# A change to a kernel

A Trainium2 kernel in raw Bass. Each change is traced through the code before it is run; then its result is given, and at the end why.

## The inputs

From the reference program:

~~~python
kernel_name = 'mk_lm_tower_d1_tok_ids1024_r4_ac8eb6'
~~~

The reference program's inputs, by name, type and shape:

~~~text
x: int32 [2, 2048]
L0_tok_emb: float32 [8000, 256]
L0_tok_wq: float32 [256, 256]
L0_tok_bq: float32 [256]
L0_tok_wk: float32 [256, 256]
L0_tok_bk: float32 [256]
L0_tok_wv: float32 [256, 256]
L0_tok_bv: float32 [256]
L0_tok_wo: float32 [256, 256]
L0_tok_bo: float32 [256]
L0_attn_f_in_w: float32 [1024, 256]
L0_attn_f_conv_w: float32 [512, 4]
L0_attn_f_conv_b: float32 [512]
L0_attn_f_xproj_w: float32 [48, 512]
L0_attn_f_dt_w: float32 [512, 16]
L0_attn_f_dt_b: float32 [512]
L0_attn_f_A_log: float32 [512, 16]
L0_attn_f_D: float32 [512]
L0_attn_f_out_w: float32 [256, 512]
L0_attn_b_in_w: float32 [1024, 256]
L0_attn_b_conv_w: float32 [512, 4]
L0_attn_b_conv_b: float32 [512]
L0_attn_b_xproj_w: float32 [48, 512]
L0_attn_b_dt_w: float32 [512, 16]
L0_attn_b_dt_b: float32 [512]
L0_attn_b_A_log: float32 [512, 16]
L0_attn_b_D: float32 [512]
L0_attn_b_out_w: float32 [256, 512]
L0_ffn_U1: float32 [256, 64]
L0_ffn_V1: float32 [64, 1024]
L0_ffn_b1: float32 [1024]
L0_ffn_U2: float32 [1024, 64]
L0_ffn_V2: float32 [64, 256]
L0_ffn_b2: float32 [256]
~~~

## The kernel

This version passes the check below. Parts that the changes do not touch are left out, as marked.

~~~python
import concourse.bass as bass
from concourse import mybir
from contextlib import ExitStack, contextmanager
import numpy as np
FP32 = mybir.dt.float32
BF16 = mybir.dt.bfloat16
I32 = mybir.dt.int32
U32 = mybir.dt.uint32
ALU = mybir.AluOpType
ACT = mybir.ActivationFunctionType
AX = mybir.AxisListType
P = 128
B, S, D = 2, 2048, 256
T = B * S
VOCAB = 8000
H, DK = 16, 16
HG = 4
G = B * H // HG
PARTS = 3
Q_PART = [0, 0, 1, 1, 0, 2, 1]
K_PART = [0, 1, 0, 1, 2, 0, 2]
KQ = DK * len(Q_PART)
KQM = KQ + PARTS
CH = 512
NC = S // CH
NT = S // P
KD = D // P
VW = 32
LN_EPS = 1e-5
DI, DS, DC, R = 512, 16, 4, 16
ND = DI // P
TC = 1024
X_B, X_C, X_DT = 0, 32, 64
X_BC = (X_B, X_C)
XPW = X_DT + R
FF, RK = 1024, 64
TWO_BF16_ONES = float(np.array([0x3F803F80], np.uint32).view(np.float32)[0])
ONE = 1
@contextmanager
def semaphores(nc):
    taken = []
    def sem(name, start=ONE):
        taken.append(nc.alloc_semaphore(name=name))
        if start:
            nc.sync.sem_inc(taken[-1], start)
        return taken[-1]
    yield sem
    nc.clear_and_free_semaphores(taken)
    nc.all_engine_barrier()
def identity(pool, tile, cleared, done):
    pool.memset(tile, 0.0).then_inc(cleared, 1)
    pool.wait_ge(cleared, ONE + 1)
    pool.affine_select(out=tile, in_=tile, compare_op=ALU.not_equal, fill=1.0, base=0,
                       pattern=[[-1, tile.shape[1]]], channel_multiplier=1).then_inc(done, 1)
def embed_and_project(nc, sem, x, emb, weights, biases, q_scr, k_scr, v_all):
    with ExitStack() as ctx:
        def sb(name, shape, dt):
            return ctx.enter_context(nc.sbuf_tensor(name, shape, dt))
        def pb(name, shape, dt):
            return ctx.enter_context(nc.psum_tensor(name, shape, dt))
        ident = sb("p_ident", [P, P], FP32)
# ... lines 62 to 69 left out
        rows = sb("p_rows", [P, 2, 4, D], FP32)
# ... lines 71 to 73 left out
        parts = [sb(f"p_parts{n}", [P, 2, PARTS, KD, CH], BF16) for n in "qk"]
# ... lines 75 to 78 left out
        w_in = sem("w_in")
        cleared, ident_ok = sem("p_cleared"), sem("p_ident_ok")
# ... lines 81 to 90 left out
        stored = [[sem(f"{n}_stored{p}") for p in range(2)] for n in "qk"]
# ... lines 92 to 96 left out
        with nc.Block() as block:
            @block.sync
            def _(sp):
                sp.dma_start(ids_i[:, :], x.rearrange("b (n p) -> (b n) p", p=P)).then_inc(ids_in, 16)
                for w, src in zip(w_sb, weights):
                    sp.dma_start(w[:, :, :], src.rearrange("(k p) n -> p k n", p=P)).then_inc(w_in, 16)
                for bc, src in zip(b_col, biases):
                    sp.dma_start(bc[:, :], src.rearrange("(k p) -> p k", p=P),
                                 allow_slow_non_contiguous=True).then_inc(w_in, 16)
                sp.dma_start(bv_row[:, :], biases[2].partition_broadcast(P)).then_inc(w_in, 16)
                for b, c, n, buf in chunks(sp):
                    for a, scr in enumerate((q_scr, k_scr)):
                        sp.wait_ge(parts_ok[a], ONE + n + 1)
                        for i in range(PARTS):
                            dst = scr[i, bass.ds(b, 1), :, bass.ds(c * CH, CH)].rearrange("b (k p) s -> p (b k) s", p=P)
                            sp.dma_start(dst, parts[a][:, buf, i]).then_inc(stored[a][buf], 16)
                for a in range(2):
                    for buf in range(2):
                        sp.wait_ge(stored[a][buf], ONE + 16 * PARTS * B * NC // 2)
            @block.gpsimd
            def _(pool):
                identity(nc.gpsimd, ident[:, :], cleared, ident_ok)
                for b, c, n, buf in chunks(pool):
                    pool.wait_ge(rows_free, ONE + n + 1)
                    pool.wait_ge(ids_ok, ONE + 1)
                    nc.gpsimd.tensor_copy(ids_c[:, buf], ids_t[:, bass.ds(n * 4, 4)]).then_inc(ids_copied, 1)
                    pool.wait_ge(ids_copied, ONE + n + 1)
                    pool.nop(nofuse=True)
                    for t in range(4):
                        nc.gpsimd.indirect_dma_start(
                            rows[:, buf, t], None, emb,
                            bass.IndirectOffsetOnAxis(ids_c[:, buf, t:t + 1], 0)).then_inc(rows_in[buf], 16)
            @block.tensor
            def _(pe):
# ... lines 131 to 162 left out
            def _(act):
                act.wait_ge(w_in, ONE + 96)
                for b, c, n, buf in chunks(act):
                    act.wait_ge(ht_ps, ONE + n + 1)
                    nc.scalar.activation(hT[:, buf], ps_t[:, :, :], ACT.Copy).then_inc(ht_ok, 1)
                    for a in range(2):
                        act.wait_ge(mm_done[a], ONE + n + 1)
                        act.wait_ge(parts_ok[a], ONE + n)
                        for m in range(KD):
                            nc.scalar.activation(full[a][:, m], ps_qk[a][:, m], ACT.Identity,
                                                 bias=b_col[a][:, m:m + 1]).then_inc(full_ok[a], 1)
            @block.vector
            def _(dve):
# ... lines 176 to 185 left out
                dve.wait_ge(w_in, ONE + 96)
                for b, c, n, buf in chunks(dve):
                    for a in range(2):
                        dve.wait_ge(full_ok[a], ONE + KD * n + KD)
                        dve.wait_ge(stored[a][buf], ONE + (n - buf) * 8 * PARTS)
                        part = [parts[a][:, buf, i] for i in range(PARTS)]
                        done = (n * 2 + a) * 3
                        nc.vector.tensor_copy(part[0], full[a][:, :, :]).then_inc(step, 1)
                        dve.wait_ge(step, ONE + done + 1)
                        nc.vector.tensor_tensor(rest[:, :, :], full[a][:, :, :], part[0], ALU.subtract).then_inc(step, 1)
                        dve.wait_ge(step, ONE + done + 2)
                        nc.vector.tensor_copy(part[1], rest[:, :, :]).then_inc(step, 1)
                        dve.wait_ge(step, ONE + done + 3)
                        nc.vector.tensor_tensor(part[2], rest[:, :, :], part[1], ALU.subtract).then_inc(parts_ok[a], 1)
                        dve.wait_ge(parts_ok[a], ONE + n + 1)
                    dve.wait_ge(v_mm, ONE + n + 1)
                    for g in range(H // HG):
                        cols = slice(g * HG * DK, (g + 1) * HG * DK)
                        last = nc.vector.tensor_tensor(
                            v_all[:, bass.ds(b, 1), g, bass.ds(c * 4, 4)].rearrange("p b t d -> p (b t) d"),
# ... lines 206 to 212 stand in the diff
        def pb(name, shape, dt):
            return ctx.enter_context(nc.psum_tensor(name, shape, dt))
        k_st = sb("a_k", [P, 2, HG, S], BF16)
        q_st = sb("a_q", [P, 2, NC, HG, CH], BF16)
        v_st = sb("a_v", [P, 2, NT, HG, VW], FP32)
        probs = sb("a_probs", [P, 2, HG, CH], FP32)
        o_sb = sb("a_o", [P, 2, CH], FP32)
        ident = sb("a_ident", [P, P], BF16)
        NM = HG * NC
        mx = sb("a_mx", [P, NM, NC], FP32)
        neg = sb("a_neg", [P, NM], FP32)
        neg_rest = sb("a_neg_rest", [P, NM], FP32)
        neg_parts = sb("a_neg_parts", [P, PARTS, NM], BF16)
        neg_rows = sb("a_neg_rows", [PARTS * NM, P], BF16)
# ... lines 227 to 233 stand in the diff
        v_staged = sem("v_staged")
        scored = sem("scored")
        exped = sem("exped")
# ... lines 237 to 244 left out
        BLK = NM * NC
# ... lines 246 to 253 left out
        def groups(eng, body):
            with eng.Fori(0, (G - 2) // 2) as i:
                for buf in range(2):
                    body(i * 2 + buf, buf, False)
            body(G - 2, 0, False)
            body(G - 1, 1, True)
# ... lines 260 to 270 stand in the diff
                                    sp.dma_start(dst[:, h], rows).then_inc(loaded[buf][h], 16)
                                else:
                                    sp.dma_start(dst[:, :, h], rows.rearrange("d (c s) -> d c s", s=CH)
                                                 ).then_inc(loaded[buf][h], 16)
                def store_neg(m, buf, c):
                    sp.wait_ge(neg_t, ONE + m + 1)
                    for i in range(PARTS):
                        dst = q_st[KQ + i:KQ + i + 1, buf, bass.ds(c, 1)].rearrange("a c h (s n) -> a (c h s) n", n=P)
# ... lines 279 to 286 stand in the diff
                def body(g, buf, last):
                    with sp.Fori(1, NC) as c:
                        store_neg(g * NC + c, buf, c)
                    if not last:
                        store_neg(g * NC + NC, 1 - buf, 0)
                        if not (isinstance(g, int) and g == G - 2):
                            sp.wait_ge(scored, ONE + (g + 1) * NC * NT * 2)
                            load(g + 2, buf)
                groups(sp, body)
            @block.gpsimd
            def _(pool):
                nc.gpsimd.memset(v_st[:, :, :, :, :], 0.0).then_inc(consts, 1)
                pool.wait_ge(consts, ONE + 1)
                nc.gpsimd.memset(v_st[:, :, :, :, DK:DK + 1], 1.0).then_inc(consts, 1)
# ... lines 301 to 306 stand in the diff
                        v_st[:, buf, :, :, 0:DK],
                        v_all.rearrange("p b g t (h d) -> p (b g) t h d", d=DK)[:, bass.ds(g, 1)]
# ... lines 309 to 334 left out
            def _(pe):
                def max_blocks(m, buf, c, first, end, loads=None):
                    for i in range(first, end):
                        h, st, tc = i // 16, i // 4 % 4, i % 4
                        if i % 16 == 0 and loads is not None:
                            pe.wait_ge(loaded[buf][h], ONE + loads)
                        before = item(i) - 3
                        if before == NEG:
                            pe.wait_ge(neg_t, ONE + m)
                        elif before > NEG:
                            pe.wait_ge(m_maxed, ONE + m * BLK + before + 2)
                        elif before >= 0:
                            pe.wait_ge(m_maxed, ONE + m * BLK + before + 3)
                        else:
                            pe.wait_ge(m_maxed, ONE + m * BLK + (1, 2, 0)[i])
                        nc.tensor.matmul(bank(i), q_st[0:KQ, buf, bass.ds(c, 1), h, st * P:(st + 1) * P].rearrange("p c n -> p (c n)"),
                                         k_st[0:KQ, buf, h, tc * CH:(tc + 1) * CH],
                                         start=True, stop=True).then_inc(m_scored, 1)
# ... lines 353 to 363 left out
                def chunk(g, buf, c, first, m_buf, m_c, with_neg):
# ... lines 365 to 373 left out
                    for t in range(NT):
                        maximum()
                        for half in range(2):
                            pe.wait_ge(exped, ONE + e * NT * 2 + t * 2 + half + 1)
# ... lines 378 to 385 left out
                        if with_neg and t == 3:
                            if m_buf is None:
                                transpose_neg(e + 1, G * NC * BLK + 2)
                            else:
                                transpose_neg(e + 1, (e + AHEAD) * BLK + NEG)
                        maximum()
                        if t > 0 or not first:
                            pe.wait_ge(exped, ONE + e * NT * 2 + t * 2 + 2)
                            if t == 1:
                                pe.wait_ge(o_copied, ONE + e)
# ... lines 396 to 405 stand in the diff
                    chunk(g, buf, 0, True, buf, AHEAD, True)
                    with pe.Fori(1, NC - AHEAD) as c:
# ... lines 408 to 419 left out
            def _(act):
                def copy_neg(m):
                    act.wait_ge(neg_ps, ONE + m + 1)
                    act.wait_ge(neg_in, ONE + 16 * PARTS * m)
                    nc.scalar.activation(neg_rows[:, :], ps_n, ACT.Copy).then_inc(neg_t, 1)
                def copy_out(g, c, e):
                    act.wait_ge(pv_done, ONE + NT * e)
                    act.wait_ge(o_stored, ONE + 16 * HG * (e - 1))
                    nc.scalar.activation(o_sb[:, 0], ps_o[:, :], ACT.Copy).then_inc(o_copied, 1)
# ... lines 429 to 432 left out
                def chunk(g, c, first, with_neg):
                    e = g * NC + c
                    for t in range(NT):
# ... lines 436 to 439 left out
                        for half in range(2):
                            act.wait_ge(scored, ONE + e * NT * 2 + t * 2 + half + 1)
                            nc.scalar.activation(probs[:, t % 2, 2 * half:2 * half + 2], ps_s[half][:, :, :], ACT.Exp,
                                                 scale=float(DK) ** -0.5).then_inc(exped, 1)
# ... lines 444 to 449 stand in the diff
                    with act.Fori(1, NC - 1 if last else NC) as c:
                        chunk(g, c, False, True)
                    if last:
                        chunk(g, NC - 1, False, False)
# ... lines 454 to 459 stand in the diff
                    for i in range(BLK):
                        dve.wait_ge(m_scored, ONE + m * BLK + i + 1)
                        if i == 0:
                            dve.wait_ge(neg_ok, ONE + m)
                        nc.vector.reduce_max(mx[:, i // NC, i % NC:i % NC + 1], bank(i), AX.X).then_inc(m_maxed, 1)
                    dve.wait_ge(m_maxed, ONE + m * BLK + BLK + 2)
                    dve.wait_ge(neg_split, ONE + m)
                    nc.vector.reduce_max(neg[:, :], mx[:, :, :], AX.X, negate=True).then_inc(neg_ok, 1)
                for buf in range(2):
                    nc.vector.memset(k_st[96:128, buf].rearrange("p h s -> p (h s)").bitcast(FP32),
                                     TWO_BF16_ONES).then_inc(ones_ok, 1)
# ... lines 471 to 543 stand in the diff
        last = nc.vector.bn_stats(stats[:, t], h[:, t])
    last.then_inc(step, 1)
    dve.wait_ge(step, ONE + 2 * n + 1)
    dve.nop(nofuse=True)
    for t in range(4):
        last = nc.vector.bn_aggr(mv[:, t], stats[:, t])
# ... lines 550 to 554 left out
        last = nc.vector.tensor_scalar(xn[:, t], h[:, t], mv[:, t, 0:1], rstd[:, t:t + 1], ALU.subtract, ALU.mult)
# ... lines 556 to 565 left out
        for buf in (1, 0):
# ... lines 567 to 572 left out
def attention_out(nc, sem, o_scr, inv_scr, wo, bo, h_scr, xn_scr):
    with ExitStack() as ctx:
        def sb(name, shape, dt):
            return ctx.enter_context(nc.sbuf_tensor(name, shape, dt))
        def pb(name, shape, dt):
            return ctx.enter_context(nc.psum_tensor(name, shape, dt))
        ident = sb("o_ident", [P, P], FP32)
# ... lines 580 to 594 left out
        w_in, cleared, ident_ok = sem("o_w_in"), sem("o_cleared"), sem("o_ident_ok")
# ... lines 596 to 602 left out
        with nc.Block() as block:
            @block.sync
            def _(sp):
                rows = B * H
# ... lines 607 to 615 left out
                heads = P // DK
                for b, c, n, buf in batch_chunks(sp):
                    sp.wait_ge(on_ok, ONE + n - buf)
                    for m in range(KD):
                        src = o_scr.rearrange("(b g) h r s -> b (g h) r s", b=B)[bass.ds(b, 1), m * heads:(m + 1) * heads, :,
                                                                               bass.ds(c * CH, CH)]
                        src = src.rearrange("b h r s -> (b h) r s")
                        sp.dma_start(o_in[:, buf, m], src[:, 0:DK]).then_inc(in_ok[buf], 16)
                        scale = inv_scr.rearrange("(b h) s -> b h s", b=B)[bass.ds(b, 1), m * heads:(m + 1) * heads,
# ... lines 625 to 628 left out
            def _(pool):
                identity(nc.gpsimd, ident[:, :], cleared, ident_ok)
                nc.gpsimd.memset(eps[:, :], LN_EPS).then_inc(eps_ok, 1)
            @block.tensor
            def _(pe):
# ... lines 634 to 653 left out
            def _(act):
                act.wait_ge(eps_ok, ONE + 1)
                for b, c, n, buf in batch_chunks(act):
                    act.wait_ge(mv_ok, ONE + n + 1)
                    nc.scalar.activation(std[:, :], mv[:, :, 1], ACT.Sqrt, bias=eps[:, :]).then_inc(std_ok, 1)
                    act.wait_ge(t_ps, ONE + n + 1)
                    act.wait_ge(x_stored[buf], ONE + (n - buf) * 8)
                    nc.scalar.activation(xt[:, buf], ps_t[:, buf], ACT.Copy).then_inc(t_ok, 1)
                    act.dma_start(h_scr[bass.ds(n * 4, 4)].rearrange("t p d -> p t d"), h[:, buf]).then_inc(h_stored[buf], 16)
                    act.wait_ge(t_ok, ONE + n + 1)
                    act.dma_start(xn_scr[bass.ds(b, 1), :, bass.ds(c * CH, CH)].rearrange("b (k p) s -> p (b k) s", p=P),
                                  xt[:, buf]).then_inc(x_stored[buf], 16)
                for buf in range(2):
                    act.wait_ge(h_stored[buf], ONE + 16 * B * NC // 2)
                    act.wait_ge(x_stored[buf], ONE + 16 * B * NC // 2)
            @block.vector
            def _(dve):
                def scale(n, buf):
                    dve.wait_ge(in_ok[buf], ONE + (n - buf) * 32 + 64)
                    dve.wait_ge(h_ps, ONE + n - buf)
                    nc.vector.tensor_tensor(o_n[:, buf], o_in[:, buf], inv[:, buf], ALU.mult).then_inc(on_ok, 1)
                def norm(n, buf):
                    dve.wait_ge(h_ps, ONE + n + 1)
                    dve.wait_ge(h_stored[buf], ONE + (n - buf) * 8)
                    nc.vector.tensor_tensor(h[:, buf], ps_h[:, buf], bias[:, None, :].to_broadcast([P, 4, D]),
                                            ALU.add).then_inc(h_ok, 1)
                    dve.wait_ge(h_ok, ONE + n + 1)
                    dve.wait_ge(t_ps, ONE + n - buf)
                    normalize(nc, dve, h[:, buf], stats, mv, std[:, :], rstd[:, :], xn[:, buf], (step, mv_ok, std_ok, xn_ok), n)
                dve.wait_ge(sums_in, ONE + 16 * NC)
                nc.vector.reciprocal(sums[:, :], sums[:, :]).then_inc(inv_ok, 1)
                dve.wait_ge(w_in, ONE + 32)
                in_steps(dve, scale, norm)
def mamba(nc, sem, tag, backward, w, win_scr, xp_scr, dtw_scr, xn_scr, y_scr):
    with ExitStack() as ctx:
        def sb(name, shape, dt):
            return ctx.enter_context(nc.sbuf_tensor(tag + name, shape, dt))
        def pb(name, shape, dt):
            return ctx.enter_context(nc.psum_tensor(tag + name, shape, dt))
        def sem_(name):
            return sem(tag + name)
        win = sb("win", [P, KD, 2 * DI], FP32)
        xc = sb("xc", [P, ND, S], FP32)
        zs = sb("zs", [P, ND, S], FP32)
        delta = sb("delta", [P, ND, S], FP32)
        du = sb("du", [P, ND, S], FP32)
        bc_parts = sb("bc_parts", [PARTS * DS, 2, S], BF16)
        sel = sb("sel", [PARTS * DS, DS, P], BF16)
        ident = sb("ident", [P, P], FP32)
        wxp = sb("wxp", [P, ND, XPW], FP32)
# ... lines 704 to 710 stand in the diff
        PAD = DC - 1
        XH = S + PAD + 1
        words = KD * S + 2 * XH + 2 * CH + 2 * PARTS * CH // 2 + CH
        stage = sb("stage", [P, max(words, 12 * TC)], FP32)
        at = 0
        def carve(shape):
            nonlocal at
            size = 1
            for s in shape:
# ... lines 720 to 725 left out
            return view.rearrange(f"p ({' '.join(names)}) -> p {' '.join(names)}", **dict(zip(names, shape)))
# ... lines 727 to 732 left out
        bc = carve([4, TC]).rearrange("p (n i) s -> p n i s", i=2)
        da = carve([4, TC])
        hs = carve([4, TC])
        ps_y = pb("ps_y", [P, 2, TC], FP32)
# ... lines 737 to 744 stand in the diff
        xp_ps, dt_ok, part1, rest_ok = sem_("xp_ps"), sem_("dt_ok"), sem_("part1"), sem_("rest_ok")
        part2, part3 = sem_("part2"), sem_("part3")
        bc_in = [sem_("bc_in0"), sem_("bc_in1")]
        dl_ps, dl_abs, dl_relu = sem_("dl_ps"), sem_("dl_abs"), sem_("dl_relu")
        dl_exp, dl_log, dl_sum, du_ok = sem_("dl_exp"), sem_("dl_log"), sem_("dl_sum"), sem_("du_ok")
        bc_ps = [sem_("b_ps"), sem_("c_ps")]
        bc_ok = [sem_("b_ok"), sem_("c_ok")]
        acur_ok, da_ok, h_ok = sem_("acur_ok"), sem_("da_ok"), sem_("h_ok")
        u_ok = sem_("u_ok")
        g_ok = sem_("g_ok")
        summed = sem_("summed")
        y_ok = sem_("y_ok")
        carry_ok, diag_ok, stored = sem_("carry_ok"), sem_("diag_ok"), sem_("stored")
        NCP = ND // 2
        NTC = S // TC
# ... lines 760 to 763 left out
        UPS = 2 * ND * NC
        def when(tc):
            return (NTC - 1) - tc if backward else tc
        def pairs(eng, body):
            def of_batch(b):
                with eng.Fori(0, NCP) as dp:
                    body(b * NCP + dp, dp)
            return of_batch
        def span(tile, dp, i, tc):
            return tile[:, bass.ds(dp * 2 + i, 1), when(tc) * TC:(when(tc) + 1) * TC].rearrange("p a s -> p (a s)")
# ... lines 774 to 785 stand in the diff
                    for p, c in enumerate(ORDER):
                        sp.wait_ge(part3, ONE + b * NC + p + 1)
                        for i in range(PARTS):
                            for j in range(2):
# ... lines 790 to 799 stand in the diff
                pool.wait_ge(ident_ok, ONE + 1)
                nc.gpsimd.memset(sel[:, :, :], 0.0).then_inc(sel_step, 1)
                for i in range(PARTS):
                    pool.wait_ge(sel_step, ONE + i + 1)
                    nc.gpsimd.affine_select(out=sel[:, :, :], in_=sel[:, :, :], compare_op=ALU.not_equal, fill=1.0,
                                            base=-i * DS, pattern=[[-1, DS], [0, P]], channel_multiplier=1
                                            ).then_inc(sel_step, 1)
                pool.wait_ge(sel_step, ONE + PARTS + 1)
                pool.sem_inc(g_ok, 4)
                pool.sem_inc(sel_ok, 1)
                def body(pair, dp):
                    for k in range(TILES):
                        m = k // 2
                        pool.wait_ge(bc_ok[1], ONE + pair * STEPS + m + 1)
                        pool.wait_ge(h_ok, ONE + pair * TILES + k + 1)
                        nc.gpsimd.tensor_tensor(da[:, k % 4], hs[:, k % 4], bc[:, m % 2, 1], ALU.mult).then_inc(g_ok, 1)
                stage_b = pairs(pool, body)
                with pool.Fori(0, B) as b:
                    for p, c in enumerate(ORDER[:-1]):
                        pool.wait_ge(dl_sum, ONE + b * NC + p + 1)
                        pool.wait_ge(xc_ok, ONE + ND * (b + 1))
# ... lines 821 to 824 left out
            def _(pe):
# ... lines 826 to 873 left out
                def project(b, p):
# ... lines 875 to 879 left out
                    for k in range(ND):
                        last = nc.tensor.matmul(ps_bc[0][0:XPW, p % 2 * CH:(p % 2 + 1) * CH], wxp[:, k],
                                                xc[:, k, c * CH:(c + 1) * CH], start=k == 0, stop=k == ND - 1)
                    last.then_inc(xp_ps, 1)
                def deltas(b, p):
                    pe.wait_ge(dt_ok, ONE + b * NC + p + 1)
                    for dt in range(ND):
                        if p:
# ... lines 888 to 898 stand in the diff
                    project(b, 0)
                    project(b, 1)
# ... lines 901 to 906 left out
                    pe.wait_ge(dl_relu, ONE + (b + 1) * NC * ND)
                    pe.wait_ge(ident_ok, ONE + 1)
                    pe.wait_ge(sel_ok, ONE + 1)
                    for buf in range(2):
                        pe.wait_ge(bc_in[buf], ONE + (b + 1) * 16 * PARTS * 2 * NC // 2)
                    pe.nop(nofuse=True)
# ... lines 913 to 923 stand in the diff
                        return
                    act.wait_ge(bc_ps[j], ONE + pair * STEPS + m + 1)
                    act.wait_ge(used, ONE + pair * TILES + 2 * m + 2)
                    nc.scalar.activation(bc[:, m % 2, j], ps_bc[j][:, :], ACT.Copy).then_inc(bc_ok[j], 1)
# ... lines 928 to 934 stand in the diff
                        m, i = divmod(k, 2)
                        act.wait_ge(summed, ONE + pair * TILES + k + 1)
                        act.nop(nofuse=True)
                        nc.scalar.activation(da[:, k % 4], span(delta, dp, i, m // DS), ACT.Exp,
                                             scale=a_cur[:, i, m % DS:m % DS + 1]).then_inc(da_ok, 1)
                        if i == 0:
                            copy(pair, m, 1, g_ok)
                            copy(pair, m + 1, 0, u_ok)
# ... lines 943 to 945 left out
                def take_x(b, dt):
                    for c in range(NC):
                        act.wait_ge(up_ps, ONE + b * UPS + dt * NC + c + 1)
                        if dt >= 2 and c == 0:
                            act.wait_ge(conv_ok, ONE + b * ND + dt - 1)
                        off = (0 if backward else PAD) + c * CH
                        nc.scalar.activation(xh[:, dt % 2, off:off + CH], bank(c), ACT.Copy).then_inc(up_ok, 1)
                def take_z(b, dt):
                    for c in range(NC):
                        act.wait_ge(up_ps, ONE + b * UPS + (ND + dt) * NC + c + 1)
                        nc.scalar.activation(zs[:, dt, c * CH:(c + 1) * CH], bank(c), ACT.Silu).then_inc(up_ok, 1)
                def silu_x(b, dt):
                    act.wait_ge(conv_ok, ONE + b * ND + dt + 1)
                    nc.scalar.activation(xc[:, dt], xc[:, dt], ACT.Silu).then_inc(xc_ok, 1)
                def delta_logs(b, p):
                    cols_c = slice(ORDER[p] * CH, (ORDER[p] + 1) * CH)
                    for dt in range(ND):
                        act.wait_ge(dl_ps, ONE + (b * NC + p) * ND + dt + 1)
                        nc.scalar.activation(delta[:, dt, cols_c], bank(dt), ACT.Abs, bias=cols[:, 1, dt:dt + 1]
                                             ).then_inc(dl_abs, 1)
                    act.wait_ge(dl_abs, ONE + (b * NC + p + 1) * ND)
                    nc.scalar.activation(delta[:, :, cols_c], delta[:, :, cols_c], ACT.Exp, scale=-1.0).then_inc(dl_exp, 1)
                    act.wait_ge(dl_exp, ONE + b * NC + p + 1)
                    nc.scalar.activation(delta[:, :, cols_c], delta[:, :, cols_c], ACT.Ln, bias=1.0).then_inc(dl_log, 1)
                with act.Fori(0, B) as b:
                    act.wait_ge(g_ok, ONE + b * NCP * TILES + 4)
                    for c in range(NC):
                        act.dma_start(xn[:, :, c * CH:(c + 1) * CH],
                                      xn_scr[bass.ds(b, 1), :, c * CH:(c + 1) * CH].rearrange("b (k p) s -> p (b k) s", p=P)
                                      ).then_inc(xn_in[c], 16)
                    take_x(b, 0)
                    take_x(b, 1)
                    take_x(b, 2)
# ... lines 979 to 985 stand in the diff
                    silu_x(b, 3)
                    take_z(b, 2)
                    take_z(b, 3)
                    for p in range(NC):
                        act.wait_ge(xp_ps, ONE + b * NC + p + 1)
                        if p >= 2:
                            act.wait_ge(dl_ps, ONE + (b * NC + p - 1) * ND)
                            act.wait_ge(bc_in[p % 2], ONE + b * 16 * PARTS * NC + 16 * PARTS * 2)
                        bank_p = slice(p % 2 * CH, (p % 2 + 1) * CH)
                        nc.scalar.activation(dt_in[0:R, p % 2], ps_bc[0][X_DT:X_DT + R, bank_p], ACT.Copy).then_inc(dt_ok, 1)
                        nc.scalar.activation(split[0:X_DT - 16, p % 2, 0], ps_bc[0][0:X_DT - 16, bank_p], ACT.Copy).then_inc(part1, 1)
# ... lines 997 to 999 left out
                        nc.scalar.activation(split[0:X_DT - 16, p % 2, 1], rest[0:X_DT - 16, :], ACT.Copy).then_inc(part2, 1)
# ... lines 1001 to 1004 left out
            def _(dve):
                dve.wait_ge(w_in, ONE + 7 * 16)
# ... lines 1007 to 1066 left out
                with dve.Fori(0, B) as b:
# ... lines 1068 to 1070 left out
                    for dt in range(ND):
                        dve.wait_ge(up_ok, ONE + b * UPS + (dt + 1) * NC + 4)
                        for tap in range(DC):
                            lo = PAD - tap if backward else tap
                            src = xh[:, dt % 2, lo:lo + S]
# ... lines 1076 to 1102 left out
def mamba_out_and_ffn(nc, sem, y_scr, ow_scr, h_scr, u1, v1, b1, u2, v2, b2, out):
# ... lines 1104 to 1106 left out
    with ExitStack() as ctx:
        def sb(name, shape, dt):
            return ctx.enter_context(nc.sbuf_tensor("ffn_" + name, shape, dt))
        def pb(name, shape, dt):
            return ctx.enter_context(nc.psum_tensor("ffn_" + name, shape, dt))
        ident = sb("ident", [P, P], FP32)
# ... lines 1113 to 1137 left out
        w_in, cleared, ident_ok, eps_ok = s_("w_in"), s_("cleared"), s_("ident_ok"), s_("eps_ok")
# ... lines 1139 to 1145 left out
        stored = [s_("stored0"), s_("stored1")]
# ... lines 1147 to 1152 left out
        with nc.Block() as block:
            @block.sync
            def _(sp):
                for z in range(2):
                    sp.dma_start(wo[:, z * ND:(z + 1) * ND], ow_scr[z]).then_inc(wo_in, 16)
                for b, c, n, buf in batch_chunks(sp):
                    sp.wait_ge(h_ps, ONE + n - buf)
                    sp.wait_ge(hb_ok, ONE + n - buf)
                    for z in range(2):
                        sp.dma_start(y[:, buf, z * ND:(z + 1) * ND],
                                     y_scr[z, bass.ds(b, 1), :, bass.ds(c * CH, CH)].rearrange("b (k p) s -> p (b k) s", p=P)
                                     ).then_inc(y_in[buf], 16)
                    sp.dma_start(h[:, buf], h_scr[bass.ds(n * 4, 4)].rearrange("t p d -> p t d")).then_inc(y_in[buf], 16)
            @block.gpsimd
            def _(pool):
                identity(nc.gpsimd, ident[:, :], cleared, ident_ok)
                nc.gpsimd.memset(eps[:, :], LN_EPS).then_inc(eps_ok, 1)
            @block.tensor
            def _(pe):
# ... lines 1172 to 1221 left out
            def _(act):
# ... lines 1223 to 1259 left out
            def _(dve):
# ... lines 1261 to 1277 left out
                dve.wait_ge(w_in, ONE + 6 * 16)
                norm(0, 0)
                chunks(dve, body)
def lm_tower(nc, a, out):
    def scratch(name, shape, dt):
        return nc.dram_tensor(name, shape, dt, kind="Internal").ap()
    q_scr = scratch("q_scr", [PARTS, B, D, S], BF16)
    k_scr = scratch("k_scr", [PARTS, B, D, S], BF16)
    o_scr = scratch("o_scr", [G, HG, DK + 1, S], FP32)
    inv_scr = scratch("inv_scr", [B * H, S], FP32)
    h_scr = scratch("h_scr", [T // P, P, D], FP32)
    xn_scr = scratch("xn_scr", [B, D, S], FP32)
    y_scr = scratch("y_scr", [2, B, DI, S], FP32)
    win_scr = scratch("win_scr", [2, D, 2 * DI], FP32)
    xp_scr = scratch("xp_scr", [2, P, ND, XPW], FP32)
    dtw_scr = scratch("dtw_scr", [2, R, DI], FP32)
# ... lines 1294 to 1307 stand in the diff
        with semaphores(nc) as sem:
            mamba(nc, sem, "fb"[z] + "_", z == 1, dirs[z], win_scr[z], xp_scr[z], dtw_scr[z], xn_scr, y_scr[z])
    with semaphores(nc) as sem:
        mamba_out_and_ffn(nc, sem, y_scr, ow_scr, h_scr, a["L0_ffn_U1"], a["L0_ffn_V1"], a["L0_ffn_b1"],
# ... lines 1312 to 1326 left out
~~~

## The check

Each version is built for the chip and then run in the instruction-level simulator with its race detector on. The run must end, and the outputs must be finite and agree with the reference within bounds. A version can fail by a data race, a semaphore race, a deadlock, NaN or inf, wrong values, a read of memory that it has not written, or a refusal by the build. The simulator fills memory that was never written with NaN and refuses most reads of bytes that still belong to an earlier tile.

## Change 1, to the kernel above

~~~diff
--- before.py
+++ after.py
@@ -206,7 +206,63 @@
                             ps_v[:, :, cols],
                             bv_row[:, None, cols].to_broadcast([P, 4, HG * DK]), ALU.add)
                     last.then_inc(v_ok, 1)
-def attention(nc, sem, q_scr, k_scr, v_all, o_scr):
+def weight_transposes(nc, sem, sb, ident, banks, dirs, win_scr, xp_scr, dtw_scr, ow_scr):
+    win = sb("w_in", [P, 2, 2 * DI // P, D], FP32)
+    xp = sb("w_xp", [R + 2 * DS, 2, DI], FP32)
+    dtw = sb("w_dt", [P, 2, ND, R], FP32)
+    ow = sb("w_out", [P, 2, KD, DI], FP32)
+    win_t = sb("w_in_t", [P, 2, KD, 2 * DI], FP32)
+    xp_t = sb("w_xp_t", [P, 2, ND, XPW], FP32)
+    dtw_t = sb("w_dt_t", [R, 2, DI], FP32)
+    ow_t = sb("w_out_t", [P, 2, ND, D], FP32)
+    loaded, pads_ok = sem("w_loaded"), sem("w_pads_ok")
+    transposed, copied, stored = sem("w_transposed"), sem("w_copied"), sem("w_stored")
+    blocks = []
+    for z in range(2):
+        for m in range(2 * DI // P):
+            for k in range(KD):
+                blocks.append((win[:, z, m, k * P:(k + 1) * P], P, P,
+                               [(win_t[:, z, k, m * P:(m + 1) * P], 0, P)]))
+        for k in range(ND):
+            cols = slice(k * P, (k + 1) * P)
+            blocks.append((xp[:, z, cols], R + 2 * DS, P,
+                           [(xp_t[:, z, k, X_DT:X_DT + R], 0, R), (xp_t[:, z, k, X_B:X_B + DS], R, R + DS),
+                            (xp_t[:, z, k, X_C:X_C + DS], R + DS, R + 2 * DS)]))
+            blocks.append((dtw[:, z, k], P, R, [(dtw_t[:, z, cols], 0, P)]))
+            for m in range(KD):
+                blocks.append((ow[:, z, m, cols], P, P, [(ow_t[:, z, k, m * P:(m + 1) * P], 0, P)]))
+    def load(eng):
+        for z, w in enumerate(dirs):
+            eng.dma_start(win[:, z], w["in_w"].rearrange("(m p) k -> p m k", p=P)).then_inc(loaded, 16)
+            eng.dma_start(xp[:, z], w["xproj_w"]).then_inc(loaded, 16)
+            eng.dma_start(dtw[:, z], w["dt_w"].rearrange("(k p) r -> p k r", p=P)).then_inc(loaded, 16)
+            eng.dma_start(ow[:, z], w["out_w"].rearrange("(m p) k -> p m k", p=P)).then_inc(loaded, 16)
+    def clear():
+        nc.gpsimd.memset(xp_t[:, :, :, :], 0.0).then_inc(pads_ok, 1)
+    def transpose(pe, i):
+        src, rows, cols, _ = blocks[i]
+        if i == 0:
+            pe.wait_ge(loaded, ONE + 8 * 16)
+        if i >= len(banks):
+            pe.wait_ge(copied, ONE + i - len(banks) + 1)
+        nc.tensor.transpose(banks[i % len(banks)][0:cols, 0:rows], src, ident[0:rows, 0:rows]).then_inc(transposed, 1)
+    def copy(act, i):
+        _, rows, cols, dsts = blocks[i]
+        if i == 0:
+            act.wait_ge(pads_ok, ONE + 1)
+        act.wait_ge(transposed, ONE + i + 1)
+        for dst, a, b in dsts:
+            last = nc.scalar.activation(dst, banks[i % len(banks)][0:cols, a:b], ACT.Copy)
+        last.then_inc(copied, 1)
+    def store(eng):
+        eng.wait_ge(copied, ONE + len(blocks))
+        for z in range(2):
+            eng.dma_start(win_scr[z].rearrange("(k p) m -> p k m", p=P), win_t[:, z]).then_inc(stored, 16)
+            eng.dma_start(xp_scr[z], xp_t[:, z]).then_inc(stored, 16)
+            eng.dma_start(dtw_scr[z], dtw_t[:, z]).then_inc(stored, 16)
+            eng.dma_start(ow_scr[z], ow_t[:, z]).then_inc(stored, 16)
+    return load, clear, transpose, copy, store, len(blocks), copied, stored
+def attention(nc, sem, q_scr, k_scr, v_all, o_scr, weights):
     with ExitStack() as ctx:
         def sb(name, shape, dt):
             return ctx.enter_context(nc.sbuf_tensor(name, shape, dt))
@@ -227,7 +283,11 @@
         ps_s = [pb(f"a_ps_s{i}", [P, 2, CH], FP32) for i in range(2)]
         ps_m = pb("a_ps_m", [P, 3, CH], FP32)
         ps_o = pb("a_ps_o", [P, CH], FP32)
+        ident32 = sb("a_ident32", [P, P], FP32)
+        w_load, w_clear, w_transpose, w_copy, w_store, w_count, w_copied, w_stored = weight_transposes(
+            nc, sem, sb, ident32, [ps_s[i // 2][:, i % 2] for i in range(4)], *weights)
         a_cleared, a_ident_ok = sem("a_cleared"), sem("a_ident_ok")
+        ident32_ok = sem("a_ident32_ok")
         consts = sem("a_consts")
         ones_ok = sem("ones_ok")
         loaded = [[sem(f"loaded{p}{h}") for h in range(HG)] for p in range(2)]
@@ -260,11 +320,12 @@
         with nc.Block() as block:
             @block.sync
             def _(sp):
-                def load(g, buf):
-                    for h in range(HG):
+                def load(g, buf, heads=range(HG), parts=range(len(Q_PART))):
+                    for h in heads:
                         for stack, scr, part in ((k_st, k_scr, K_PART), (q_st, q_scr, Q_PART)):
                             src = scr.rearrange("a b (g h d) s -> a (b g) h d s", h=HG, d=DK)
-                            for i, a in enumerate(part):
+                            for i in parts:
+                                a = part[i]
                                 rows = src[a, bass.ds(g, 1), h].rearrange("g d s -> (g d) s")
                                 dst = stack[i * DK:(i + 1) * DK, buf]
                                 if stack is k_st:
@@ -279,8 +340,11 @@
                         sp.dma_start(dst, neg_rows[i * NM:(i + 1) * NM, :]).then_inc(neg_in, 16)
                     sp.wait_ge(neg_in, ONE + 16 * PARTS * (m + 1))
                     sp.nop(nofuse=True)
+                first_parts, last_part = range(len(Q_PART) - 1), [len(Q_PART) - 1]
+                load(0, 0, [0], first_parts)
                 sp.wait_ge(ones_ok, ONE + 1)
-                load(0, 0)
+                load(0, 0, [0], last_part)
+                load(0, 0, range(1, HG))
                 store_neg(0, 0, 0)
                 sp.wait_ge(ones_ok, ONE + 2)
                 load(1, 1)
@@ -301,6 +365,8 @@
                 pool.wait_ge(consts, ONE + 2)
                 identity(nc.gpsimd, ident[:, :], a_cleared, a_ident_ok)
                 pool.wait_ge(a_ident_ok, ONE + 1)
+                nc.gpsimd.tensor_copy(ident32[:, :], ident[:, :]).then_inc(ident32_ok, 1)
+                w_clear()
                 def stage_v(g, buf):
                     pool.nop(nofuse=True)
                     nc.gpsimd.tensor_copy(
@@ -396,10 +462,18 @@
                             values(buf, (t - 1) % NT)
                 pe.wait_ge(a_ident_ok, ONE + 1)
                 pe.wait_ge(consts, ONE + 2)
-                max_blocks(0, 0, 0, 0, BLK, 16 * 2 * len(Q_PART))
+                PER_BLOCK = 2
+                W_BLOCKS = w_count // PER_BLOCK
+                max_blocks(0, 0, 0, 0, BLK - W_BLOCKS, 16 * 2 * len(Q_PART))
+                pe.wait_ge(ident32_ok, ONE + 1)
+                for i in range(W_BLOCKS):
+                    for j in range(PER_BLOCK):
+                        w_transpose(pe, PER_BLOCK * i + j)
+                    max_blocks(0, 0, 0, BLK - W_BLOCKS + i, BLK - W_BLOCKS + i + 1, 16 * 2 * len(Q_PART))
                 max_blocks(1, 0, 1, 0, NEG)
                 transpose_neg(0, BLK + NEG)
                 max_blocks(1, 0, 1, NEG, BLK)
+                pe.wait_ge(w_copied, ONE + w_count)
                 def body(g, buf, last):
                     pe.wait_ge(v_staged, ONE + g + 1)
                     pe.nop(nofuse=True)
@@ -444,6 +518,10 @@
                         if t == 0 and not first:
                             copy_out(g, c - 1, e)
                 act.sem_inc(exped, 2)
+                w_load(act)
+                for i in range(w_count):
+                    w_copy(act, i)
+                w_store(act)
                 copy_neg(0)
                 def body(g, buf, last):
                     chunk(g, 0, True, True)
@@ -454,6 +532,7 @@
                     copy_out(g, NC - 1, g * NC + NC)
                 groups(act, body)
                 act.wait_ge(o_stored, ONE + 16 * HG * G * NC)
+                act.wait_ge(w_stored, ONE + 8 * 16)
             @block.vector
             def _(dve):
                 def maxima(m):
@@ -471,73 +550,6 @@
                 dve.sem_inc(m_maxed, 2)
                 with dve.Fori(0, G * NC) as m:
                     maxima(m)
-def transpose_weights(nc, sem, dirs, win_scr, xp_scr, dtw_scr, ow_scr):
-    with ExitStack() as ctx:
-        def sb(name, shape, dt):
-            return ctx.enter_context(nc.sbuf_tensor(name, shape, dt))
-        ident = sb("w_ident", [P, P], FP32)
-        win = sb("w_in", [P, 2, 2 * DI // P, D], FP32)
-        xp = sb("w_xp", [R + 2 * DS, 2, DI], FP32)
-        dtw = sb("w_dt", [P, 2, ND, R], FP32)
-        ow = sb("w_out", [P, 2, KD, DI], FP32)
-        win_t = sb("w_in_t", [P, 2, KD, 2 * DI], FP32)
-        xp_t = sb("w_xp_t", [P, 2, ND, XPW], FP32)
-        dtw_t = sb("w_dt_t", [R, 2, DI], FP32)
-        ow_t = sb("w_out_t", [P, 2, ND, D], FP32)
-        NB = 4
-        ps = [ctx.enter_context(nc.psum_tensor(f"w_ps{i}", [P, CH], FP32)) for i in range(NB)]
-        loaded, cleared, ident_ok = sem("w_loaded"), sem("w_cleared"), sem("w_ident_ok")
-        pads_ok = sem("w_pads_ok")
-        transposed, copied, stored = sem("w_transposed"), sem("w_copied"), sem("w_stored")
-        blocks = []
-        for z in range(2):
-            for m in range(2 * DI // P):
-                for k in range(KD):
-                    blocks.append((win[:, z, m, k * P:(k + 1) * P], P, P,
-                                   [(win_t[:, z, k, m * P:(m + 1) * P], 0, P)]))
-            for k in range(ND):
-                cols = slice(k * P, (k + 1) * P)
-                blocks.append((xp[:, z, cols], R + 2 * DS, P,
-                               [(xp_t[:, z, k, X_DT:X_DT + R], 0, R), (xp_t[:, z, k, X_B:X_B + DS], R, R + DS),
-                                (xp_t[:, z, k, X_C:X_C + DS], R + DS, R + 2 * DS)]))
-                blocks.append((dtw[:, z, k], P, R, [(dtw_t[:, z, cols], 0, P)]))
-                for m in range(KD):
-                    blocks.append((ow[:, z, m, cols], P, P, [(ow_t[:, z, k, m * P:(m + 1) * P], 0, P)]))
-        with nc.Block() as block:
-            @block.sync
-            def _(sp):
-                for z, w in enumerate(dirs):
-                    sp.dma_start(win[:, z], w["in_w"].rearrange("(m p) k -> p m k", p=P)).then_inc(loaded, 16)
-                    sp.dma_start(xp[:, z], w["xproj_w"]).then_inc(loaded, 16)
-                    sp.dma_start(dtw[:, z], w["dt_w"].rearrange("(k p) r -> p k r", p=P)).then_inc(loaded, 16)
-                    sp.dma_start(ow[:, z], w["out_w"].rearrange("(m p) k -> p m k", p=P)).then_inc(loaded, 16)
-                sp.wait_ge(copied, ONE + len(blocks))
-                for z in range(2):
-                    sp.dma_start(win_scr[z].rearrange("(k p) m -> p k m", p=P), win_t[:, z]).then_inc(stored, 16)
-                    sp.dma_start(xp_scr[z], xp_t[:, z]).then_inc(stored, 16)
-                    sp.dma_start(dtw_scr[z], dtw_t[:, z]).then_inc(stored, 16)
-                    sp.dma_start(ow_scr[z], ow_t[:, z]).then_inc(stored, 16)
-                sp.wait_ge(stored, ONE + 8 * 16)
-            @block.gpsimd
-            def _(pool):
-                identity(nc.gpsimd, ident[:, :], cleared, ident_ok)
-            @block.tensor
-            def _(pe):
-                pe.wait_ge(ident_ok, ONE + 1)
-                pe.wait_ge(loaded, ONE + 8 * 16)
-                for i, (src, rows, cols, _) in enumerate(blocks):
-                    if i >= NB:
-                        pe.wait_ge(copied, ONE + i - NB + 1)
-                    nc.tensor.transpose(ps[i % NB][0:cols, 0:rows], src, ident[0:rows, 0:rows]).then_inc(transposed, 1)
-            @block.vector
-            def _(dve):
-                nc.vector.memset(xp_t[:, :, :, :], 0.0).then_inc(pads_ok, 1)
-                dve.wait_ge(pads_ok, ONE + 1)
-                for i, (_, rows, cols, dsts) in enumerate(blocks):
-                    dve.wait_ge(transposed, ONE + i + 1)
-                    for dst, a, b in dsts:
-                        last = nc.vector.tensor_copy(dst, ps[i % NB][0:cols, a:b])
-                    last.then_inc(copied, 1)
 def normalize(nc, dve, h, stats, mv, std, rstd, xn, sems, n):
     step, mv_ok, std_ok, xn_ok = sems
     for t in range(4):
@@ -704,7 +716,7 @@
         wdt = sb("wdt", [R, DI], FP32)
         conv_w = sb("conv_w", [P, ND, DC], FP32)
         cols = sb("cols", [P, 3, ND], FP32)
-        a_neg = sb("a_neg", [P, ND, DS], FP32)
+        a_log = sb("a_log", [P, ND, DS], FP32)
         a_cur = sb("a_cur", [P, 2, DS], FP32)
         diag = sb("diag", [P, 2, P], FP32)
         carry = sb("carry", [P, DS, 2], FP32)
@@ -737,8 +749,8 @@
         ps_bc = [pb(f"ps_bc{i}", [P, TC], FP32) for i in range(2)]
         NH = TC // CH
         w_in, cleared, ident_ok = sem_("w_in"), sem_("cleared"), sem_("ident_ok")
-        sel_step, sel_ok, a_step, a_ok = sem_("sel_step"), sem_("sel_ok"), sem_("a_step"), sem_("a_ok")
-        win_in = sem_("win_in")
+        sel_step, sel_ok, a_step = sem_("sel_step"), sem_("sel_ok"), sem_("a_step")
+        win_in = [sem_("win_x_in"), sem_("win_z_in")]
         xn_in = [sem_(f"xn_in{c}") for c in range(NC)]
         up_ps, up_ok = sem_("up_ps"), sem_("up_ok")
         pad_ok, conv_step, conv_ok, xc_ok = sem_("pad_ok"), sem_("conv_step"), sem_("conv_ok"), sem_("xc_ok")
@@ -774,12 +786,14 @@
         with nc.Block() as block:
             @block.sync
             def _(sp):
-                sp.dma_start(win[:, :, :], win_scr.rearrange("(k p) m -> p k m", p=P)).then_inc(win_in, 16)
+                for half in range(2):
+                    sp.dma_start(win[:, :, half * DI:(half + 1) * DI],
+                                 win_scr[:, half * DI:(half + 1) * DI].rearrange("(k p) m -> p k m", p=P)).then_inc(win_in[half], 16)
                 sp.dma_start(conv_w[:, :, :], w["conv_w"].rearrange("(k p) c -> p k c", p=P)).then_inc(w_in, 16)
                 for i, name in enumerate(("conv_b", "dt_b", "D")):
                     sp.dma_start(cols[:, i], w[name].rearrange("(k p) -> p k", p=P),
                                  allow_slow_non_contiguous=True).then_inc(w_in, 16)
-                sp.dma_start(a_neg[:, :, :], w["A_log"].rearrange("(k p) n -> p k n", p=P)).then_inc(w_in, 16)
+                sp.dma_start(a_log[:, :, :], w["A_log"].rearrange("(k p) n -> p k n", p=P)).then_inc(w_in, 16)
                 sp.dma_start(wxp[:, :, :], xp_scr).then_inc(w_in, 16)
                 sp.dma_start(wdt[:, :], dtw_scr).then_inc(w_in, 16)
                 with sp.Fori(0, B) as b:
@@ -790,10 +804,13 @@
                                 sp.dma_start(bc_parts[i * DS:(i + 1) * DS, j, c * CH:(c + 1) * CH],
                                              split[X_BC[j]:X_BC[j] + DS, p % 2, i]).then_inc(bc_in[p % 2], 16)
                     with sp.Fori(0, NCP) as dp:
-                        sp.wait_ge(y_ok, ONE + (b * NCP + dp + 1) * NTC * 2 + 1)
-                        sp.dma_start(y_scr[bass.ds(b, 1), bass.ds(dp * 2 * P, 2 * P)].rearrange("b (k p) s -> p (b k) s", p=P),
-                                     zs[:, bass.ds(dp * 2, 2), :]).then_inc(stored, 16)
-                sp.wait_ge(stored, ONE + 16 * B * NCP)
+                        for tc in range(NTC):
+                            sp.wait_ge(y_ok, ONE + (b * NCP + dp) * NTC * 2 + 2 * tc + 3)
+                            steps = slice(when(tc) * TC, (when(tc) + 1) * TC)
+                            sp.dma_start(y_scr[bass.ds(b, 1), bass.ds(dp * 2 * P, 2 * P), steps]
+                                         .rearrange("b (k p) s -> p (b k) s", p=P),
+                                         zs[:, bass.ds(dp * 2, 2), steps]).then_inc(stored, 16)
+                sp.wait_ge(stored, ONE + 16 * B * NCP * NTC)
             @block.gpsimd
             def _(pool):
                 identity(nc.gpsimd, ident[:, :], cleared, ident_ok)
@@ -888,11 +905,13 @@
                             pe.wait_ge(dl_relu, ONE + (b * NC + p - 1) * ND + dt + 1)
                         nc.tensor.matmul(ps_y[:, dt // NH, (dt % NH) * CH:(dt % NH + 1) * CH], wdt[:, dt * P:(dt + 1) * P],
                                          dt_in[0:R, p % 2], start=True, stop=True).then_inc(dl_ps, 1)
-                pe.wait_ge(win_in, ONE + 16)
+                pe.wait_ge(win_in[0], ONE + 16)
                 pe.sem_inc(summed, 4)
                 with pe.Fori(0, B) as b:
                     pe.wait_ge(y_ok, ONE + b * NCP * NTC * 2 + 1)
                     for m in range(2 * ND):
+                        if m == ND:
+                            pe.wait_ge(win_in[1], ONE + 16)
                         up(b, m)
                     pe.wait_ge(w_in, ONE + 7 * 16)
                     pe.wait_ge(xc_ok, ONE + ND * (b + 1))
@@ -913,11 +932,6 @@
                     stage_b(b)
             @block.scalar
             def _(act):
-                act.wait_ge(w_in, ONE + 7 * 16)
-                nc.scalar.activation(a_neg[:, :, :], a_neg[:, :, :], ACT.Exp).then_inc(a_step, 1)
-                act.wait_ge(a_step, ONE + 1)
-                nc.scalar.activation(a_neg[:, :, :], a_neg[:, :, :], ACT.Copy, scale=-1.0).then_inc(a_ok, 1)
-                act.wait_ge(a_ok, ONE + 1)
                 act.sem_inc(up_ok, 4)
                 def copy(pair, m, j, used):
                     if m >= STEPS:
@@ -928,7 +942,9 @@
                 def body(pair, dp):
                     act.wait_ge(da_ok, ONE + pair * TILES)
                     act.nop(nofuse=True)
-                    nc.scalar.activation(a_cur[:, :, :], a_neg[:, bass.ds(dp * 2, 2), :], ACT.Copy).then_inc(acur_ok, 1)
+                    nc.scalar.activation(a_cur[:, :, :], a_log[:, bass.ds(dp * 2, 2), :], ACT.Exp).then_inc(a_step, 1)
+                    act.wait_ge(a_step, ONE + pair + 1)
+                    nc.scalar.activation(a_cur[:, :, :], a_cur[:, :, :], ACT.Copy, scale=-1.0).then_inc(acur_ok, 1)
                     copy(pair, 0, 0, u_ok)
                     act.wait_ge(acur_ok, ONE + pair + 1)
                     for k in range(TILES):
@@ -979,7 +995,7 @@
                     silu_x(b, 0)
                     take_x(b, 3)
                     silu_x(b, 1)
-                    act.wait_ge(stored, ONE + 16 * NCP * b)
+                    act.wait_ge(stored, ONE + 16 * NCP * NTC * b)
                     take_z(b, 0)
                     silu_x(b, 2)
                     take_z(b, 1)
@@ -1294,14 +1310,12 @@
     ow_scr = scratch("ow_scr", [2, P, ND, D], FP32)
     names = ("in_w", "conv_w", "conv_b", "xproj_w", "dt_w", "dt_b", "A_log", "D", "out_w")
     dirs = [{n: a[f"L0_attn_{z}_{n}"] for n in names} for z in "fb"]
-    with semaphores(nc) as sem:
-        transpose_weights(nc, sem, dirs, win_scr, xp_scr, dtw_scr, ow_scr)
     with nc.sbuf_tensor("v_all", [P, B, H // HG, NT, HG * DK], FP32) as v_all:
         with semaphores(nc) as sem:
             embed_and_project(nc, sem, a["x"], a["L0_tok_emb"], [a[f"L0_tok_w{n}"] for n in "qkv"],
                               [a[f"L0_tok_b{n}"] for n in "qkv"], q_scr, k_scr, v_all)
         with semaphores(nc) as sem:
-            attention(nc, sem, q_scr, k_scr, v_all, o_scr)
+            attention(nc, sem, q_scr, k_scr, v_all, o_scr, (dirs, win_scr, xp_scr, dtw_scr, ow_scr))
     with semaphores(nc) as sem:
         attention_out(nc, sem, o_scr, inv_scr, a["L0_tok_wo"], a["L0_tok_bo"], h_scr, xn_scr)
     for z in range(2):
~~~

### Trace

1. Hunks in order.
 - 206: adds `weight_transposes` (SBUF `w_*`, semaphores `w_loaded`, `w_pads_ok`, `w_transposed`, `w_copied`, `w_stored`); `attention` gains `weights`.
 - 227: `ident32`, four `ps_s` banks passed as `banks`, `a_ident32_ok`.
 - 260 and 279: `load` takes `heads` and `parts`; head 0's first six parts go before `ones_ok`.
 - 301: pool copies `ident32` and clears `xp_t`.
 - 396: PE interleaves transposes with score blocks and waits on `w_copied`.
 - 444 and 454: ACT loads, copies, stores, and waits on `w_stored`.
 - 471: the old stage goes.
 - 704 to 979: mamba's `a_neg` becomes `a_log`, `a_ok` goes, `win_in` becomes two semaphores, y is stored per `tc`, `stored` counts change, ACT's opening `w_in` wait goes.
 - 1294: call sites.

2. Space in attention, bytes per partition. `v_all` 2·4·16·64·4 = 32768; `k_st` 32768; `q_st` 32768; `v_st` 16384; `probs` 16384; `o_sb` 4096; small tiles about 992. Sum 136160. New: `win` 16384, `xp` 4096, `dtw` 512, `ow` 8192, `win_t` 16384, `xp_t` 2560, `dtw_t` 4096, `ow_t` 8192, `ident32` 512, together 60928. The total is 197088 against about 208 KiB = 212992, the usable size given on the Trainium skill's SBUF page. PSUM adds nothing: 4 + 3 + 1 banks as before.

3. Early loads. `first_parts` is 0..5, so rows 0..95 of `k_st` and `q_st`. The memset not yet awaited is `k_st[96:128, buf]`. Part 6 is rows 96..111 and comes after `sp.wait_ge(ones_ok, ONE + 1)`, as do heads 1..3. Head 0 still gets 14 DMAs, 224 increments, and PE waits `16 * 2 * len(Q_PART)` = 224, the full count. The rows are disjoint, so nothing overlaps.

4. Block counts. Per z: 8·2 = 16 `win` blocks and 4·(1+1+2) = 16 others; `w_count` = 64. `W_BLOCKS` = 32 and `BLK` = 16·4 = 64. PE does score blocks 0..31, then for i = 0..31 two transposes and block 32+i. Loads of heads 2 and 3 are awaited at i = 32 and 48, since `i % 16 == 0` is tested on the block index. All 64 blocks and all 64 transposes are issued.

5. Is the transpose/copy ring safe and live? Transpose 0 waits `loaded` at ONE + 128, the total of 8 DMAs. Transpose 4 waits `copied >= ONE + 1`, block 0, the previous user of bank 0. Transpose 63 waits ONE + 60, block 59. ACT's copy i waits `transposed >= ONE + i + 1`. The interleaved score blocks wait on DVE's `m_maxed`, and DVE's `maxima(0)` waits only on PE, on its own earlier `m_maxed` increments and on `neg_ok`/`neg_split` at ONE. ACT waits on `pads_ok`, which pool gives after its own chain. No cycle closes.

6. Do the `ps_s` banks have another user then? The definition of `bank` is left out. The printed `before = item(i) - 3` and the 3-bank `ps_m` indicate that max blocks rotate through `ps_m`, and `ps_s[half]` is what ACT's Exp reads in `chunk`. The first chunk comes after `pe.wait_ge(w_copied, ONE + w_count)`, so score matmuls find every weight copy finished. While the transposes run, PE writes one bank and ACT reads another, with the ring of step 5 keeping them on different ones.

7. Shapes and operands. `xp` block: source [48, 128], output [128, 48], identity [48, 48]; the three copies take columns 0:16, 16:32, 32:48 into X_DT, X_B, X_C. `dtw`: source [128, 16], output [16, 128], copy to `dtw_t[:, z, cols]` on 16 partitions. Sources and identity are both fp32, and PSUM output is fp32. ACT may read PSUM and write SBUF. Pool touches only SBUF (`ident`, `ident32`, `xp_t`).

8. First reads. `ident32` is written by pool after `pool.wait_ge(a_ident_ok, ONE + 1)`, and PE waits `ident32_ok`. `xp_t` padding is cleared by pool; ACT waits `pads_ok` at block 0, before any write or store of `xp_t`. Only the last of the three `xp` copies increments `copied`; the PSUM page calls ScalarE's queue strict FIFO, though that line speaks of the queue rather than of writes landing. All but the last few are also followed by many later ACT instructions. The final blocks are `ow` ones with one copy each. The store waits for all 64.

9. ACT's new position. After the store is issued it runs `copy_neg(0)`, which needs `neg_ps` from PE's `transpose_neg(0, ...)`. PE reaches that after transposes that ACT has already served. SP's `store_neg(0, 0, 0)` waits `neg_t`, later but met. `exped` got its 2 before. `w_stored` is awaited at ONE + 128 at ACT's end, then `semaphores` ends with a barrier, so mamba and the FFN read finished scratch.

10. Mamba without ACT's `w_in` wait. What does ACT read? `cols[:, 1]` in `delta_logs`, after `dl_ps`; PE issues that after `pe.wait_ge(w_in, ONE + 7 * 16)`. `a_log` is read in `body`; before it the printed loop waits `xp_ps`, which PE increments in `project`, also after that wait. The place of the `stage_b` call is in left-out lines, but it needs the deltas. `cols` and `a_log` are ordered through PE.

11. `a_cur`. Pair 0: wait `da_ok >= ONE`, Exp into `a_cur`, `a_step` reaches ONE + 1, awaited, Copy scaled by -1, `acur_ok` ONE + 1, awaited before use. Pair 3: `da_ok >= ONE + 3·TILES` covers the previous pair's scale reads; `a_step` ONE + 4. The value is still -exp(A_log). Whether left-out lines name `a_neg` or `a_ok` cannot be seen.

12. `win_in`. x blocks m = 0..3 use columns 0..511, half 0; m = 4 waits `win_in[1]`. Each semaphore has one DMA of 16, and the second batch's wait is already met. The body of `up` is not printed, but `take_z` pairs (ND + dt) with z columns.

13. y stores. The PE wait `ONE + b * NCP * NTC * 2 + 1` at b = 0 implies one starting credit. For pair 0, tc = 0 waits ONE + 3, two real increments; tc = 1 waits ONE + 5, equal to the old threshold. Pair 3: ONE + 15 and ONE + 17. Are the first two increments those of tc = 0? ACT's `span(delta, dp, i, m // DS)` walks tc outermost with two i per tc, which gives two per tc; the DVE lines are left out. `steps` uses the same `when(tc)`, so backward stores the half that was made first. The other half is disjoint columns.

14. `stored`. Each batch gives NCP·NTC = 4 DMAs, 64. ACT waits 64·b before `take_z(b, 0)`; batch 1's stores need `y_ok` that follows that `take_z`, so they cannot fill the count. SP's end wait is 16·2·2·2 = 128, the total.

15. Weighing. No failure follows from the printed lines. The riskiest new access is the transposes borrowing the `ps_s` banks during the prologue; `pe.wait_ge(w_copied, ONE + w_count)` closes it against the first scores, and `pe.wait_ge(copied, ONE + i - len(banks) + 1)` within the ring. What remains is the unseen order of `y_ok` increments and any unseen use of the removed names. The forecast is a pass.

Verdict before the run: it passes the check (chance of passing: 85 in 100).

### Result

The version passed the check.

## Why change 1 passed

A near version failed with a semaphore race:

~~~text
SemaphoreRace: PE (I-10798) waits for semaphore $106 f_win_in >= 17, which can be met by SP (I-10193) (incremented it to 1), SP (I-10236) (incremented it to 17) and also by SP (I-10193) (incremented it to 1), SP (I-10237) (incremented it to 33): on hardware the wait may pass after either.
~~~

From that version to this one:

~~~diff
--- before.py
+++ after.py
@@ -751,5 +751,5 @@
         w_in, cleared, ident_ok = sem_("w_in"), sem_("cleared"), sem_("ident_ok")
         sel_step, sel_ok, a_step = sem_("sel_step"), sem_("sel_ok"), sem_("a_step")
-        win_in = sem_("win_in")
+        win_in = [sem_("win_x_in"), sem_("win_z_in")]
         xn_in = [sem_(f"xn_in{c}") for c in range(NC)]
         up_ps, up_ok = sem_("up_ps"), sem_("up_ok")
@@ -789,5 +789,5 @@
                 for half in range(2):
                     sp.dma_start(win[:, :, half * DI:(half + 1) * DI],
-                                 win_scr[:, half * DI:(half + 1) * DI].rearrange("(k p) m -> p k m", p=P)).then_inc(win_in, 16)
+                                 win_scr[:, half * DI:(half + 1) * DI].rearrange("(k p) m -> p k m", p=P)).then_inc(win_in[half], 16)
                 sp.dma_start(conv_w[:, :, :], w["conv_w"].rearrange("(k p) c -> p k c", p=P)).then_inc(w_in, 16)
                 for i, name in enumerate(("conv_b", "dt_b", "D")):
@@ -906,5 +906,5 @@
                         nc.tensor.matmul(ps_y[:, dt // NH, (dt % NH) * CH:(dt % NH + 1) * CH], wdt[:, dt * P:(dt + 1) * P],
                                          dt_in[0:R, p % 2], start=True, stop=True).then_inc(dl_ps, 1)
-                pe.wait_ge(win_in, ONE + 16)
+                pe.wait_ge(win_in[0], ONE + 16)
                 pe.sem_inc(summed, 4)
                 with pe.Fori(0, B) as b:
@@ -912,5 +912,5 @@
                     for m in range(2 * ND):
                         if m == ND:
-                            pe.wait_ge(win_in, ONE + 32)
+                            pe.wait_ge(win_in[1], ONE + 16)
                         up(b, m)
                     pe.wait_ge(w_in, ONE + 7 * 16)
~~~

The place that could most easily break is the split load of `win`. Two DMAs from SP now fill the halves, and PE starts on the first half before it waits for the second. This version gives each DMA its own semaphore, `.then_inc(win_in[half], 16)`, so `pe.wait_ge(win_in[0], ONE + 16)` can be met only by the x half and `pe.wait_ge(win_in[1], ONE + 16)` only by the z half.

The near version put both DMAs on one `win_in` and waited for `ONE + 16`, then `ONE + 32`. The message shows the first wait: `f_win_in >= 17` is reached after I-10193 (1) with I-10236 (17), or with I-10237 (33). The message numbers fit the starting 1 plus 16 per DMA.

The rule is the DMA page's: two DMAs in flight that share a semaphore can fill each other's count, because each posts its increments per engine and completion is not FIFO per issuing engine. So PE could pass the wait with part of the x half still not landed. The second wait, at the full total, had no such ambiguity.

A wait for the total of all DMAs, as `loaded` at `ONE + 8 * 16` has, is sound on one semaphore.

The trace in hindsight. The forecast was right. Step 12 decided it: "Each semaphore has one DMA of 16" is the fact that the near version lacked, though step 15 ranked the borrowed `ps_s` banks as the riskiest access and did not name this one. Recounted: 64 blocks, 32 interleaved trips, 60928 added bytes and `stored` at 128 all hold. Step 6 rested on the unprinted `bank`, steps 10, 11 and 13 on unprinted lines around `stage_b`, `a_neg`/`a_ok` and `y_ok`; step 12 on the unprinted body of `up`. The pass settles those doubts for the check only; the chip was not run.

To carry over. When one DMA is split in two so that a consumer can start on the first part, check that each part has its own semaphore, or that the second part's increments are ordered after the wait or after the first part's increments; otherwise a partial count on a shared one can be met by the other part's increments.
